# A change to a kernel

A Trainium2 kernel in raw Bass. Each change is traced through the code before it is run; then its result is given, and at the end why.

## The inputs

From the reference program:

~~~python
kernel_name = 'mk_macaron_d1_jaxref_r4_8deaf8'
~~~

The reference program's inputs, by name, type and shape:

~~~text
L0_attn_h: float32 [2, 2048, 256]
L0_attn_down_w: float32 [64, 256]
L0_attn_up_w: float32 [256, 64]
L0_attn_conv_w: float32 [3, 64, 4]
L0_attn_conv_b: float32 [3, 64]
L0_attn_Wr_w: float32 [3, 64, 64]
L0_attn_Wr_b: float32 [3, 64]
L0_attn_Wi_w: float32 [3, 64, 64]
L0_attn_Wi_b: float32 [3, 64]
L0_attn_log_a: float32 [3, 64]
L0_attn_out_w: float32 [3, 64, 64]
L0_attn_norm_w: float32 [3, 64]
L0_ffn_Wr: float32 [256, 8]
L0_ffn_br: float32 [8]
L0_ffn_ln_g: float32 [256]
L0_ffn_ln_b: float32 [256]
L0_ffn_W1: float32 [8, 256, 1024]
L0_ffn_b1: float32 [8, 1024]
L0_ffn_W2: float32 [8, 1024, 256]
L0_ffn_b2: float32 [8, 256]
~~~

## The kernel

This version passes the check below. Parts that the changes do not touch are left out, as marked.

~~~python
from contextlib import ExitStack, nullcontext
import concourse.bass as bass
from concourse import mybir
ALU = mybir.AluOpType
ACT = mybir.ActivationFunctionType
F32 = mybir.dt.float32
BF16 = mybir.dt.bfloat16
I32 = mybir.dt.int32
AX = mybir.AxisListType
ds = bass.ds
P = 128
LN_EPS = 1e-5
RMS_EPS = 1e-6
LOG1P_TERMS = 8
SUB = 24
LN_POW = [984, 1272, 1657, 1969]
LN_WIDE = [1008, 1297, 1681, 1971]
LN_LOGITS = [4080, 5161, 6816, 8377]
LN_KEEP_LOGITS = [1032, 1276, 1705, 2114]
DOWN = [4081, 5162, 6817, 8378]
KEEP_DOWN = [1033, 1278, 1707, 2115]
LN_MOMENTS = [[984, 985], [1272, 1273], [1656, 1657], [1968, 1969]]
LN_TRANSPOSE = [[3984, 4032], [5112, 5136], [6624, 6672], [8232, 8256]]
LN_KEEP = [[984, 1008], [1273, 1275], [1657, 1704], [2042, 2112]]
UP = [[5664, 5736], [7392, 7680], [8736, 8856], [10368, 10440]]
ADD = [[1417, 1440], [1850, 1874], [2209, 2211], [2593, 2616]]
SPREAD = [[4082, 5163, 6818, 8424], [4608, 5810, 7682, 9168], [5160, 6528, 8233, 9840]]
RESCALE = [[1009, 1299, 1729, 2093], [1152, 1444, 1875, 2280], [1296, 1612, 2064, 2429]]
TAP = [[1034, 1321, 1752, 2117], [1176, 1465, 1924, 2282], [1277, 1656, 2043, 2472]]
CONVOLVE = [[1032, 1344, 1752, 2137], [1153, 1464, 1877, 2304], [1298, 1680, 2066, 2472]]
GATES = [[4224, 5496, 7104, 8641], [4776, 5976, 7684, 9312], [5208, 6819, 8376, 10008]]
TANH = [[1056, 1368, 1800, 2161], [1177, 1512, 1925, 2328], [1320, 1706, 2113, 2496]]
GATE_INPUT = [[1080, 1392, 1800, 2210], [1224, 1512, 1970, 2352], [1320, 1728, 2092, 2520]]
ROOT = [[1080, 1417, 1920, 2232], [1224, 1536, 1968, 2376], [1344, 1753, 2116, 2544]]
SCAN = [[1104, 1418, 1848, 2256], [1248, 1560, 2016, 2400], [1368, 1776, 2136, 2544]]
PROJECT = [[4512, 5760, 7440, 9072], [5088, 6336, 8160, 9672], [5568, 7200, 8640, 10296]]
SQUARES = [[1128, 1440, 1922, 2280], [1272, 1608, 2040, 2424], [1369, 1801, 2160, 2592]]
NORMS = [[4560, 5808, 7681, 9120], [5113, 6480, 8208, 9792], [5616, 7248, 8688, 10344]]
RMS_ROOT = [[1129, 1464, 1923, 2281], [1274, 1609, 2041, 2448], [1416, 1921, 2162, 2593]]
INVERSE = [[1128, 1442, 1873, 2259], [1274, 1610, 2042, 2427], [1416, 1849, 2208, 2592]]
R_POW = [[None, None, 0, 72], [1464, 1968, 2280, 2640]]
R_CHOOSE = [[None, None, 48, 97], [1488, 1972, 2328, 2688]]
R_EXP = [[None, None, 72, 120], [1513, 2016, 2329, 2736]]
R_RANKS = [[None, None, 264, 552], [6096, 8088, 9408, 10968]]
R_PLACE = [[None, None, 72, 120], [1536, 2040, 2376, 2736]]
R_COUNTS = [[None, None, 408, 648], [6264, 8209, 9600, 11040]]
R_KEEP_COUNTS = [[None, None, 96, 144], [1561, 2041, 2401, 2760]]
# ... lines 48 to 51 left out
R_TURN_LOGITS = [[None, None, None, 216], [5809, 7683, 9024, 10536]]
R_MOMENTS = [[[None, None], [None, None], [None, None], [1, 49]], [[1441, 1443], [1872, 1876], [2257, 2258], [2594,
    2617]]]
R_SCATTER = [[[None, None, None, None], [None, None, None, None], [73, 120, 168, 216], [264, 312, 360, 408]],
    [[1560, 1608, 1656, 1704], [2040, 2088, 2136, 2160], [2376, 2424, 2472, 2520], [2760, 2808, 2856, 2904]]]
TABLE_PARTS = [[[None, None, None, None, None, None], [168, 216, 217, 264, 265, None]], [[1584, 1608, 1609, 1611,
    1613, 1704], [2065, 2088, 2089, 2090, 2091, 2112], [2424, 2425, 2426, 2428, 2430, 2496], [2761, 2784, 2785,
    2786, 2787, None]]]
LAYER_COLUMNS = 0
EXP_LOG_A = 0
LOG_SIGMOID = 2
def macaron_block(nc, h, down_w, up_w, conv_w, conv_b, gate_r_w, gate_r_b, gate_i_w, gate_i_b, log_a, out_w, norm_w,
                  router_w, router_b, ln_g, ln_b, w1_in, b1_in, w2_in, b2_in, out):
    NB, L, D = h.shape
    NT = NB * L // P
    NC = 4
    HC = NC // 2
    TPC = L // NC // P
    CH = L // NC
    KD = D // P
    E = router_w.shape[1]
    F = w1_in.shape[2]
    FC = F // P
    NL, DO = conv_b.shape
    T = NB * L
    NTH = NT // 2
    TH = T // 2
    FFNS = 2
    REGION = T + P
    PART = E * (P - 1)
    FULL = -(-(TH - PART) // P)
    EARLY = ((FULL,), (4, 9, 8))
    UPTO = ((1, NC - 1), tuple(range(NC)))
    FIRST = [[sum(e[:s]) for s in range(len(e) + 1)] for e in EARLY]
    TAKEN = (P * FULL, T - T // NC - PART)
    LAST = [(T - t + PART) // P for t in TAKEN]
    FIXED = (NT, NT)
    SLOTS = [FIRST[p][-1] + LAST[p] for p in range(FFNS)]
    COUNT = [list(e) + [LAST[p]] for p, e in enumerate(EARLY)]
    WITH = (FULL + E, (TH + PART) // P, (T - T // NC + PART) // P)
    PLACE = [[i + sum(b <= i for b in FIRST[0][1:]) for i in range(SLOTS[0])]]
    PLACE.append([PLACE[0][-1] + 1 + i + sum(b <= i for b in FIRST[1]) for i in range(SLOTS[1])])
    ENTRIES = max(map(max, COUNT))
    TABLES = [(p, s) for p in range(FFNS) for s in range(len(COUNT[p]))]
    EAGER = 4
    LATER = E - EAGER
    W1S = 3
    WE = KD * F
    C_MEAN, C_RS, C_GATE, C_ID = D, D + 1, D + 2, D + 3
    RW = D + 4
    RING = 5
    NJ = NB * TPC
# ... lines 104 to 108 left out
    routed = [nc.dram_tensor(f"routed_rows{f}", [E * REGION, RW], F32, kind="Internal").ap() for f in range(FFNS)]
    x_mid = nc.dram_tensor("x_middle", [T, D], F32, kind="Internal").ap()
    with ExitStack() as ctx:
        def sb(name, shape, dt=F32):
            return ctx.enter_context(nc.sbuf_tensor(name, shape, dt))
        def sem(name):
            return ctx.enter_context(nc.semaphore(name))
        def sems(name, n):
            return [sem(f"{name}{i}") for i in range(n)]
        bank = [ctx.enter_context(nc.psum_tensor(f"bank{i}", [P, 512], F32)) for i in range(8)]
# ... lines 119 to 122 left out
        rows_bcj = rows[:, :].rearrange("p (b c j w) -> p b c j w", b=NB, c=NC, j=TPC)
        ident = sb("ident", [P, P])
        wr = sb("wr", [P, KD * E])
        WC = P // (NB * KD)
# ... lines 127 to 133 left out
        NV = E * FC + 2 * KD + 5 * NL
        vec = sb("vec", [P, NV])
        V_G, V_B = E * FC, E * FC + KD
        V_CB, V_RB, V_IB, V_LA, V_NW = (E * FC + 2 * KD + i * NL for i in range(5))
        U_CB, U_RB, U_IB, U_LS, U_NW, NU = 4, 5, 6, 7, 8, 9
# ... lines 139 to 158 left out
        LARGE = NC * E * ENTRIES
# ... lines 160 to 163 left out
        NS = TPC * NB
        rms_s = sb("rms_s", [P, HC * NS])
        rms_i = sb("rms_i", [P, HC * NS])
        RAW_D = 3 * NL * P
# ... lines 168 to 210 left out
        SEG = max(max(COUNT[0][0] * 3, COUNT[1][-1], 2 * max(EARLY[1])) * E, LATER * COUNT[0][0])
# ... lines 212 to 230 left out
        res = [[sb(f"res{i}_{s}", [P, D]) for s in range(2)] for i in range(2)]
        b_in = [bank[0][:, s * D:(s + 1) * D] for s in range(2)]
        b_hid = [bank[1], bank[2]]
        b_out = [bank[3][:, s * D:(s + 1) * D] for s in range(2)]
        bk = [[bank[4], bank[5]], [bank[6], bank[7]]]
        s_par = sem("params_loaded")
        s_rt = sem("router_weights_loaded")
# ... lines 238 to 304 left out
        N_PAR = 24
        block = ctx.enter_context(nc.Block())
        def tile_of(c, b, j, lo, n):
            return rows[:, (b * NC * TPC + c * TPC + j) * RW + lo:(b * NC * TPC + c * TPC + j) * RW + lo + n]
        def column_of(c, col):
            return rows_bcj[:, :, c, :, col]
        def tables_at(p, s):
            return TABLES.index((p, s)) + 1
        def slots_used(eng, p):
            eng.wait_ge(s_tab, tables_at(p, len(COUNT[p]) - 1))
            return eng.value_load(tab_used[p][0:1, 0:1], min_val=FIXED[p], max_val=SLOTS[p])
        def routed_sem(p, c):
            return s_sc[p][c // HC] if p == 0 else s_sc[p][c]
        def turn(l, c):
            return c // HC * NL + l + 1
        def expert_of(eng, p, i):
            return eng.value_load(tab_b[p][0:1, i:i + 1], min_val=0, max_val=(E - 1) * FC)
        def has_tile(eng, used, p, i):
            return nullcontext() if i < FIXED[p] else eng.If(used > i)
        @block.sync
        def _(sp):
            def second_weights(e):
                sp.dma_start(w2[:, e * WE:(e + 1) * WE].rearrange("p (c d) -> p c d", c=FC),
                             w2_rows[e * F:(e + 1) * F, :].rearrange("(c p) d -> p c d", p=P)).then_inc(s_w, 16)
            def load_parameters():
                n_par = [0]
                def load(dst, src):
                    sp.dma_start(dst, src).then_inc(s_par, 16)
                    n_par[0] += 1
                    if n_par[0] % 6 == 0:
                        second_weights(n_par[0] // 6 - 1)
# ... lines 336 to 353 left out
            def load_x(stage, c, sequences=range(NB)):
                src = x_in if stage == 0 else x_mid
                for b in sequences:
                    t0 = (b * NC + c) * TPC
                    sp.dma_start(rows_t[:, t0:t0 + TPC, 0:D],
                                 src[t0 * P:(t0 + TPC) * P, :].rearrange("(j p) d -> p j d", p=P)
                                 ).then_inc(s_x[stage][c * NB + b], 16)
            def empty_rows(r):
                sp.dma_start(routed[r].rearrange("(e q) w -> q e w", e=E)[0:P, :, :],
                             fill[:, None, :].to_broadcast([P, E, RW])).then_inc(s_fill[r], 16)
            def second_weights_by_use(k):
                eb = sp.value_load(later[0:1, k:k + 1], min_val=EAGER * FC, max_val=(E - 1) * FC)
                sp.dma_start(w2[:, ds(eb * (WE // FC), WE)].rearrange("p (c d) -> p c d", c=FC),
                             w2_rows[ds(eb * (F // FC), F), :].rearrange("(c p) d -> p c d", p=P)).then_inc(s_wl[k], 16)
            def slot_rows(p, i):
                row = sp.value_load(tab_row[p][0:1, i:i + 1], min_val=0, max_val=E * REGION - P)
                if i >= RING:
                    sp.wait_ge(m_s[p][i % RING], i // RING * 16)
                sp.dma_start(pay[p][i % RING][:, :], routed[p][ds(row, P), :]).then_inc(m_pay[p][i % RING], 16)
            def slot_weights(p, i):
                eb = expert_of(sp, p, i)
                if i >= W1S:
                    sp.wait_ge(m_h[p], 2 * (i - W1S) + 2)
                sp.dma_start(w1[i % W1S][:, :].rearrange("p (k f) -> p k f", k=KD),
                             w1_rows[ds(eb * (D // FC), D), :].rearrange("(k p) f -> p k f", p=P)
                             ).then_inc(m_w[p][i % W1S], 16)
            def next_weights(p, i):
                if i in FIRST[p]:
                    sp.wait_ge(s_tab, tables_at(p, FIRST[p].index(i)))
                slot_weights(p, i)
            def next_rows(p, i):
                if i in FIRST[p]:
# ... lines 386 to 388 left out
                    sp.wait_ge(s_tab, tables_at(p, s))
                    for c in range(UPTO[p][s - 1] + 1 if s else 0, UPTO[p][s] + 1):
                        of_sem = NTH * 16 if p == 0 else NJ * 16
                        sp.wait_ge(routed_sem(p, c), of_sem)
                    if i:
# ... lines 394 to 399 left out
            def results_stored(p, used):
                for k in range(RING):
                    sp.wait_ge(m_s[p][k], 16 * len(range(k, used, RING)))
            def first_pass():
                n = SLOTS[0]
                for i in range(n):
                    if i + W1S == FIXED[0]:
                        used = slots_used(sp, 0)
                    if i + W1S < n:
                        with has_tile(sp, used if i + W1S >= FIXED[0] else None, 0, i + W1S):
                            next_weights(0, i + W1S)
                    if i + RING - 1 < n:
                        with has_tile(sp, used if i + W1S >= FIXED[0] else None, 0, i + RING - 3):
                            next_rows(0, i + RING - 1)
                    if i + 2 < LATER:
                        second_weights_by_use(i + 2)
                    if i == 3:
                        empty_rows(0)
                    if i == FIRST[0][1]:
                        empty_rows(1)
                    if i in WITH:
                        for j in range(i - RING, i):
                            with has_tile(sp, used if i + W1S >= FIXED[0] else None, 0, j):
                                sp.wait_ge(m_s[0][j % RING], j // RING * 16 + 16)
                        load_x(1, WITH.index(i))
            def between_passes():
                used = slots_used(sp, 0)
                for i in range(EARLY[1][0]):
                    next_rows(1, i)
                for u in range(FIXED[0], SLOTS[0] + 1):
                    with sp.If(used == u):
                        for i in range(W1S):
                            last = max(j for j in range(u) if j % W1S == i)
                            sp.wait_ge(m_h[0], 2 * last + 2)
                            next_weights(1, i)
                        results_stored(0, u)
                load_x(1, NC - 1)
            def last_pass():
                n = SLOTS[1]
                for i in range(FIXED[1] - W1S):
                    next_weights(1, i + W1S)
                    next_rows(1, i + RING - 1)
                used = slots_used(sp, 1)
                def tail(i):
                    with sp.If(used == i):
                        results_stored(1, i)
                    if i < n:
                        with sp.If(used > i):
                            next_weights(1, i)
                            if i + 2 < n:
                                next_rows(1, i + 2)
                            tail(i + 1)
                next_rows(1, FIXED[1] + 1)
                tail(FIXED[1])
# ... lines 454 to 477 left out
        def _(pool):
            g = nc.gpsimd
            g.memset(ident[:, :], 0.0)
            pool.drain()
            g.affine_select(out=ident[:, :], in_=ident[:, :], compare_op=ALU.not_equal, fill=1.0, base=0,
                            pattern=[[-1, P]], channel_multiplier=1).then_inc(s_c1, 1)
            g.memset(tri_f[:, :], 1.0)
# ... lines 485 to 511 left out
            def powers(m, c):
                pool.wait_ge(s_mv[m], c + 1)
                k = m > 0 and m == LN
                n = NJ if k else 2 * NJ
                g.tensor_tensor(inv_std[k][c % 2][:, 0:n], var_eps[k][c % 2][:, 0:n], minus_half[:, 0:n], ALU.pow
                                ).then_inc(s_pow[m], 1)
            def route(f, c, part):
                pool.wait_ge(s_ds[f], c + 1)
                for k in range(2 * part, 2 * part + 2):
                    t = (k // TPC * NC + c) * TPC + k % TPC
                    g.indirect_dma_start(
                        out=routed[f], out_offset=bass.IndirectOffsetOnAxis(ap=dest[:, t:t + 1], axis=0),
                        in_=rows[:, t * RW:(t + 1) * RW], in_offset=None,
                        bounds_check=E * REGION - 1, oob_is_err=False).then_inc(routed_sem(f, c), 16)
            last_token = pool.to_reg(T - 1)
            def store(p, i):
                pool.wait_ge(m_r[p], i + 1)
                g.indirect_dma_start(
                    out=x_out if p else x_mid,
                    out_offset=bass.IndirectOffsetOnAxis(ap=pay[p][i % RING][:, C_ID:C_ID + 1].bitcast(I32), axis=0),
                    in_=res[p][i % 2][:, :], in_offset=None, bounds_check=last_token, oob_is_err=False
                ).then_inc(m_s[p][i % RING], 16)
            def beside(at):
                for k in range(SUB * at, SUB * (at + 1)):
                    for c in range(NC):
                        if k == LN_POW[c]:
                            powers(LN, c)
                        for f, m in ((0, R1), (1, R2)):
                            if k == R_POW[f][c]:
                                powers(m, c)
                            for part in range(NJ // 2):
                                if k == R_SCATTER[f][c][part]:
                                    route(f, c, part)
            def half_through(p, i):
                pool.wait_ge(m_h[p], i * 2 + 1)
            def first_pass():
                n = SLOTS[0]
                for i in range(n + 2):
                    if i in FIRST[0][1:]:
                        beside(2 * (PLACE[0][i] - 1))
                    if i == FIXED[0]:
                        used = slots_used(pool, 0)
                    if i >= 2:
                        with has_tile(pool, used if i >= FIXED[0] else None, 0, i - 2):
                            store(0, i - 2)
                    if i < n:
                        beside(2 * PLACE[0][i])
                        with has_tile(pool, used if i >= FIXED[0] else None, 0, i):
                            half_through(0, i)
                        beside(2 * PLACE[0][i] + 1)
            def last_pass():
                n = SLOTS[1]
                for i in range(FIXED[1]):
                    if i in FIRST[1]:
                        beside(2 * (PLACE[1][i] - 1))
                    if i >= 2:
                        store(1, i - 2)
                    beside(2 * PLACE[1][i])
                    half_through(1, i)
                    beside(2 * PLACE[1][i] + 1)
                used = slots_used(pool, 1)
                def tail(i):
                    with pool.If(used == i):
                        store(1, i - 2)
                        store(1, i - 1)
                    if i < n:
                        with pool.If(used > i):
                            store(1, i - 2)
                            tail(i + 1)
                tail(FIXED[1])
# ... lines 582 to 591 left out
        def _(dve):
# ... lines 593 to 602 left out
            for n in range(NB * KD):
                last = v.tensor_copy(pick[n * WC:n * WC + E, n // KD * E:n // KD * E + E], ident[n * WC:n * WC + E, n * WC:n * WC + E])
            last.then_inc(s_c2, 1)
            dve.wait_ge(s_c1, 3)
            def moments(m, c, part):
                k = int(m == LN)
                mvs, ve = mv[k][c % 2], var_eps[k][c % 2]
                if m != R2:
                    dve.wait_ge(s_x[m][c * NB + part], 16)
                    tiles = [(part, j) for j in range(TPC)]
                else:
                    tiles = [(b, 2 * part + j) for j in range(2) for b in range(NB)]
                dve.drain()
# ... lines 616 to 629 left out
            def wide(c):
                dve.wait_ge(s_pow[LN], c + 1)
                if c >= HC:
                    dve.wait_ge(r_y[c % 2], turn(NL - 1, c - HC))
                    dve.drain()
                rs = inv_std[1][c % 2][:, 0:NJ].rearrange("p (b j) -> p j b", b=NB)
                v.tensor_copy(r_a_b[c % 2].rearrange("p (j b n) -> p j b n", b=NB, n=DO),
                              rs[:, :, :, None].to_broadcast([P, TPC, NB, DO])).then_inc(r_si[c % 2], 1)
            def centre_down():
                dve.wait_ge(s_par, 16 * N_PAR)
                raw = rec[0:DO, RAW_D:RAW_D + D]
                v.tensor_reduce(mean_d[0:DO, 0:1], raw, AX.X, ALU.add)
                dve.drain()
                v.scalar_tensor_tensor(out=raw, in0=mean_d[0:DO, 0:1].to_broadcast([DO, D]), scalar=-1.0 / D, in1=raw,
                                       op0=ALU.mult, op1=ALU.add).then_inc(s_dnc, 1)
            def centre_router():
                dve.wait_ge(s_rt, 16)
                dve.wait_ge(s_wrc, 1)
                v.scalar_tensor_tensor(out=wr_c[:, :].rearrange("p (k w) -> p k w", k=KD)[:, :, 0:E],
                                       in0=bank[3][:, None, 0:E].to_broadcast([P, KD, E]), scalar=-1.0 / D,
                                       in1=wr[:, :].rearrange("p (k e) -> p k e", k=KD), op0=ALU.mult, op1=ALU.add
                                       ).then_inc(s_wrk, 1)
            def jx(a):
                return a[:, :].rearrange("p (j e) -> p j e", e=E)
            def per_e(a):
                return a[:, None, :].to_broadcast([P, NJ, E])
            def per_j(a):
                return a[:, :, None].to_broadcast([P, NJ, E])
# ... lines 658 to 712 left out
            def keep_counts(f, c):
                dve.wait_ge(s_cnt[f], c + 1)
                v.tensor_copy(cnt_c[:, c, :], bk[c % 2][0][:, 2 * NJ * E:2 * NJ * E + E]).then_inc(s_kept[f], 1)
                dve.drain()
            def tables(f, s, part):
                n, upto = COUNT[f][s], UPTO[f][s]
                last = s + 1 == len(COUNT[f])
                c0 = 0 if f == 0 else upto
                classes = upto + 1 - c0
                kinds = classes + (1 if f and not last else 0)
                m = kinds * E
                i0 = FIRST[f][s]
                rw, tb, of = (t[f][:, i0:i0 + n] for t in (tab_row, tab_b, tab_off))
                large = m * n > SEG
                bs = (beyond_l if large else beyond_s)[:, 0:n * (m - 1)].rearrange("p (t e) -> p t e", e=m - 1)
                jp = (jump_l if large else jump_s)[:, 0:n * (m - 1)].rearrange("p (t e) -> p t e", e=m - 1)
                def by_kind(a):
                    return a[:, 0:m].rearrange("p (k e) -> p k e", e=E)
                def for_kinds(a):
                    return a[:, None, :].to_broadcast([P, kinds, E])
                if part == 0:
                    if s == 0:
                        v.memset(done[:, :], 0.0)
                        v.tensor_copy(row_done[:, :], e_base[:, :])
                        dve.drain()
                    left = (classes - 1 if not last else classes) * E
                    whole = slice(left, left + E)
                    if not last:
# ... lines 741 to 855 left out
            def layer_columns():
                dve.wait_ge(s_tpe, 1)
                v.tensor_copy(lay_l[:, :, U_CB], vec[:, V_CB:V_CB + NL])
                v.tensor_copy(lay_l[:, :, U_NW], vec[:, V_NW:V_NW + NL])
                v.tensor_scalar(lay_l[:, :, U_RB], vec[:, V_RB:V_RB + NL], 0.5, None, ALU.mult)
                v.tensor_scalar(lay_l[:, :, U_IB], vec[:, V_IB:V_IB + NL], 0.5, None, ALU.mult)
                v.scalar_tensor_tensor(out=a0, in0=la, scalar=-1.0, in1=la, op0=ALU.mult, op1=ALU.max).then_inc(s_absla, 1)
# ... lines 863 to 882 left out
            def unit(l, u):
                return lay[:, l * NU + u:l * NU + u + 1]
            def convolve(l, c):
                cc = c % 2
                seq = seq_b[cc]
                if c == 0:
                    v.memset(seq[:, 0:3], 0.0)
                else:
                    v.tensor_copy(seq[:, 0:3], past_cols[:, l * 3:l * 3 + 3])
                dve.wait_ge(r_c0[c % 2], turn(l, c))
# ... lines 893 to 900 left out
            def gate_input(l, c):
                cc = c % 2
                dve.wait_ge(r_t[c % 2], turn(l, c))
                v.scalar_tensor_tensor(out=r_ti_b[cc], in0=r_ti_b[cc], scalar=1.0, in1=r_x_b[cc], op0=ALU.add, op1=ALU.mult)
                dve.drain()
                dve.wait_ge(r_ti[c % 2], turn(l, c))
                v.tensor_scalar(r_x_b[cc], r_a_b[cc], 1.0, 0.0, ALU.subtract, ALU.min)
                dve.drain()
                v.scalar_tensor_tensor(out=r_x_b[cc], in0=r_a_b[cc], scalar=1.0, in1=r_x_b[cc], op0=ALU.add, op1=ALU.mult
                                       ).then_inc(r_q[c % 2], 1)
            def scan(l, c):
                cc = c % 2
                dve.wait_ge(r_gt[c % 2], turn(l, c))
                v.tensor_tensor(r_x_b[cc], r_x_b[cc], r_ti_b[cc], ALU.mult)
                dve.drain()
                prev = 0.0 if c == 0 else state[:, l:l + 1]
                v.tensor_tensor_scan(r_a_b[cc], r_a_b[cc], r_x_b[cc], prev, ALU.mult, ALU.add).then_inc(r_h[c % 2], 1)
                dve.drain()
                v.tensor_copy(state[:, l:l + 1], r_a_b[cc][:, CH - 1:CH])
            def inverse(l, c):
                cc = c % 2
                dve.wait_ge(r_sr[c % 2], turn(l, c))
                one = slice(cc * NS, (cc + 1) * NS)
                v.reciprocal(rms_i[:, one], rms_s[:, one])
                dve.drain()
                if l == NL - 1:
                    return
                v.tensor_copy(r_a_b[cc].rearrange("p (g n) -> p g n", n=DO), rms_i[:, one, None].to_broadcast([P, NS, DO])
                              ).then_inc(r_si[c % 2], 1)
            def rescale(l, c):
                cc = c % 2
                dve.wait_ge(r_rb[c % 2], turn(l, c))
                if l == 0:
                    dve.wait_ge(s_seq, c + 1)
                v.tensor_tensor(seq_b[cc][:, 3:3 + CH], r_ti_b[cc], bk[cc][0][:, :], ALU.mult).then_inc(r_xx[c % 2], 1)
            def add_recurrence(c, hh):
                cc = c % 2
                dve.wait_ge(s_up, c * 2 + hh + 1)
                for j in range(2):
                    for b in range(NB):
                        r = tile_of(c, b, 2 * hh + j, 0, D)
                        f = cc * NS + (2 * hh + j) * NB + b
                        last = v.scalar_tensor_tensor(out=r, in0=bk[cc][b][:, j * D:(j + 1) * D], scalar=rms_i[:, f:f + 1],
                                                      in1=r, op0=ALU.mult, op1=ALU.add)
                last.then_inc(s_add, 1)
# ... lines 946 to 984 left out
            def norm(p, i):
                dve.wait_ge(m_pay[p][i % RING], i // RING * 16 + 16)
                if i >= 2:
                    dve.wait_ge(m_xt[p], i - 1)
                a = pay[p][i % RING]
                v.tensor_scalar(mn[p][i % 2][:, :], a[:, 0:D], a[:, C_MEAN:C_MEAN + 1], a[:, C_RS:C_RS + 1],
                                ALU.subtract, ALU.mult).then_inc(m_xn[p], 1)
                token = a[:, C_ID:C_ID + 1].bitcast(I32)
                v.tensor_tensor(token, token, tab_off[p][:, i:i + 1], ALU.add)
            def activate(p, i):
                eb = expert_of(dve, p, i)
                dve.wait_ge(m_h[p], i * 2 + 2)
                for c in range(FC // 2, FC):
                    last = v.tensor_scalar(act_t[i % 2][:, c * P:(c + 1) * P], b_hid[1][:, c % 4 * P:(c % 4 + 1) * P],
                                           vec[:, ds(eb + c, 1)], 0.0, ALU.add, ALU.max)
                last.then_inc(m_a[p], 1)
# ... lines 1001 to 1013 left out
            def begin_stage(p, i):
                if i >= 2:
                    finish(p, i - 2)
                beside(2 * (PLACE[p][i] - 1))
                norm(p, i)
                norm(p, i + 1)
            def next_norm(p, i):
                if i < SLOTS[p] and i not in FIRST[p] and i - 1 not in FIRST[p]:
                    norm(p, i)
            def next_finish(p, i):
                if i >= 0 and i + 1 not in FIRST[p][1:]:
                    finish(p, i)
            def slot_in_front(p, i):
                if i in FIRST[p][1:]:
                    finish(p, i - 1)
                else:
                    next_finish(p, i - 2)
            def first_pass():
                n = SLOTS[0]
                for i in range(n + 2):
                    if i in FIRST[0][1:]:
                        begin_stage(0, i)
                    if i < FIXED[0]:
                        slot_in_front(0, i)
                        next_norm(0, i + 2)
                        beside(2 * PLACE[0][i])
                        activate(0, i)
                        beside(2 * PLACE[0][i] + 1)
                        continue
                    if i == FIXED[0]:
                        used = slots_used(dve, 0)
                    with has_tile(dve, used, 0, i - 2):
                        finish(0, i - 2)
                    if i < n:
                        if i + 2 < n:
                            with dve.If(used > i):
                                norm(0, i + 2)
                        beside(2 * PLACE[0][i])
                        with dve.If(used > i):
                            activate(0, i)
                        beside(2 * PLACE[0][i] + 1)
            def last_pass():
                n = SLOTS[1]
                for i in range(FIXED[1]):
                    if i in FIRST[1]:
                        begin_stage(1, i)
                    slot_in_front(1, i)
                    next_norm(1, i + 2)
                    beside(2 * PLACE[1][i])
                    activate(1, i)
                    beside(2 * PLACE[1][i] + 1)
                used = slots_used(dve, 1)
                def tail(i):
                    with dve.If(used == i):
                        finish(1, i - 2)
                        finish(1, i - 1)
                    if i < n:
                        with dve.If(used > i):
                            finish(1, i - 2)
                            next_norm(1, i + 2)
                            activate(1, i)
                            tail(i + 1)
                tail(FIXED[1])
# ... lines 1077 to 1100 left out
        def _(act):
            a = nc.scalar
            def parameters():
                act.wait_ge(s_tp, 1)
                a.activation(vec[:, :], bank[0][:, 0:NV], ACT.Copy).then_inc(s_tpe, 1)
                for m in range(3):
                    a.activation(rec_t[:, m * NL * P:(m + 1) * NL * P], bank[1 + m][:, 0:NL * P], ACT.Copy)
                a.activation(down_t[:, :], bank[0][:, P:P + KD * DO], ACT.Copy)
                a.activation(up_t[:, :], bank[0][:, 2 * P:2 * P + D], ACT.Copy)
                for b in range(NB):
                    last = a.activation(up_r[b * DO:(b + 1) * DO, b * E:(b + 1) * E],
                                        bank[1][b * DO:(b + 1) * DO, NL * P:NL * P + E], ACT.Copy)
                last.then_inc(s_tpe, 1)
            def exp_log_a():
                act.wait_ge(s_absla, 1)
                a.activation(logs[:, 8:8 + NL], logs[:, 0:NL], ACT.Exp, scale=-1.0).then_inc(s_expla, 1)
            def keep(m, c, part):
                for n in range(2 * part, 2 * part + 2):
                    act.wait_ge(s_tr[m], c * 4 + n + 1)
                    if n == 0 and (m, c) != (R1, 0):
                        if c == 0:
                            act.wait_ge(s_lg[R1], NC)
                        else:
                            act.wait_ge(s_lg[m], c)
                            if m == LN:
                                act.wait_ge(s_dn, c)
                    a.activation(xn_t[:, n // KD, n % KD, :], bk[c % 2][n % 2][:, :], ACT.Copy).then_inc(s_te[m], 1)
            def keep_logits(m, c):
                act.wait_ge(s_lg[m], c + 1)
                if c >= HC:
                    act.wait_ge(s_ls[m], c - 1)
                elif m == LN:
                    act.wait_ge(s_ls[R1], NC - HC + c + 1)
                a.activation(lg_t[c % 2][:, :], bk[c % 2][0][:, :], ACT.Copy).then_inc(s_lk[m], 1)
            def exponentials(f, c):
                act.wait_ge(s_ex[f], c + 1)
                a.activation(expo[c % 2][:, :], below[c % 2][:, :], ACT.Exp).then_inc(s_exd[f], 1)
            def keep_down(c):
                act.wait_ge(s_dn, c + 1)
                if c >= HC:
                    act.wait_ge(s_ls[1], c - 1)
                a.activation(r_ti_b[c % 2], bk[c % 2][1][:, :], ACT.Copy).then_inc(s_seq, 1)
            def unit(l, u):
                return lay[:, l * NU + u:l * NU + u + 1]
            def tap(l, c):
                act.wait_ge(r_xx[c % 2], turn(l, c))
                if (l, c) == (0, 0):
                    act.wait_ge(s_lsd, 1)
                a.activation(r_x_b[c % 2], seq_b[c % 2][:, 3:3 + CH], ACT.Identity, scale=unit(l, 3), bias=unit(l, U_CB)
                             ).then_inc(r_c0[c % 2], 1)
            def gates(l, c):
                cc = c % 2
                act.wait_ge(r_g[c % 2], turn(l, c))
                for b in range(NB):
                    o = NB - 1 - b
                    last = a.activation(r_ti_b[cc][b * DO:(b + 1) * DO, :], bk[cc][1][o * DO:(o + 1) * DO, :], ACT.Tanh,
                                        scale=0.5, bias=unit(l, U_IB)[o * DO:(o + 1) * DO, :])
                last.then_inc(r_t[c % 2], 1)
                a.activation(r_a_b[cc], bk[cc][0][:, :], ACT.Tanh, scale=0.5, bias=unit(l, U_RB))
                act.drain()
                a.activation(r_a_b[cc], r_a_b[cc], ACT.Exp, scale=unit(l, U_LS), bias=unit(l, U_LS)).then_inc(r_ti[c % 2], 1)
            def root(l, c):
                act.wait_ge(r_q[c % 2], turn(l, c))
                a.activation(r_x_b[c % 2], r_x_b[c % 2], ACT.Sqrt, scale=-0.25).then_inc(r_gt[c % 2], 1)
            def squares(l, c):
                cc = c % 2
                act.wait_ge(r_y[c % 2], turn(l, c))
                a.activation(r_x_b[cc], bk[cc][0][:, :], ACT.Square)
                a.activation(r_ti_b[cc], bk[cc][0][:, :], ACT.Copy, scale=unit(l, U_NW)).then_inc(r_yk[c % 2], 1)
            def rms_root(l, c):
                cc = c % 2
                act.wait_ge(r_ss[c % 2], turn(l, c))
                a.activation(rms_s[:, cc * NS:(cc + 1) * NS], bk[cc][1][:, 0:NS], ACT.Sqrt, scale=1.0 / DO,
                             bias=eps_rms[:, :]).then_inc(r_sr[c % 2], 1)
# ... lines 1175 to 1204 left out
            def affine(p, i):
                act.wait_ge(m_xt[p], i + 1)
                for k in range(KD):
                    last = a.activation(mn_t[p][i % 2][:, k * P:(k + 1) * P], b_in[i % 2][:, k * P:(k + 1) * P],
                                        ACT.Identity, scale=vec[:, V_G + k:V_G + k + 1], bias=vec[:, V_B + k:V_B + k + 1])
                last.then_inc(m_xk[p], 1)
            def activate(p, i):
                eb = expert_of(act, p, i)
                act.wait_ge(m_h[p], i * 2 + 1)
                if i >= 2:
                    act.wait_ge(m_y[p], i - 1)
                for c in range(FC // 2):
                    last = a.activation(act_t[i % 2][:, c * P:(c + 1) * P], b_hid[0][:, c * P:(c + 1) * P], ACT.Relu,
                                        bias=vec[:, ds(eb + c, 1)])
                last.then_inc(m_b[p], 1)
            def begin_stage(p, i):
                beside(2 * (PLACE[p][i] - 1))
                act.wait_ge(s_tab, tables_at(p, FIRST[p].index(i)))
                affine(p, i)
            def next_affine(p, i):
                if i < SLOTS[p] and i not in FIRST[p]:
                    affine(p, i)
            def first_pass():
                n = SLOTS[0]
                for i in range(n):
                    if i in FIRST[0][1:]:
                        begin_stage(0, i)
                    if i == FIXED[0]:
                        used = slots_used(act, 0)
                    if i < FIXED[0]:
                        next_affine(0, i + 1)
                        beside(2 * PLACE[0][i])
                        activate(0, i)
                    else:
                        with act.If(used > i):
                            next_affine(0, i + 1)
                            activate(0, i)
                    beside(2 * PLACE[0][i] + 1)
            def last_pass():
                n = SLOTS[1]
                for i in range(FIXED[1]):
                    if i in FIRST[1]:
                        begin_stage(1, i)
                    next_affine(1, i + 1)
                    beside(2 * PLACE[1][i])
                    activate(1, i)
                    beside(2 * PLACE[1][i] + 1)
                used = slots_used(act, 1)
                def tail(i):
                    if i < n:
                        with act.If(used > i):
                            next_affine(1, i + 1)
                            activate(1, i)
                            tail(i + 1)
                tail(FIXED[1])
            for part in range(2):
                keep(R1, 0, part)
            keep_logits(R1, 0)
            for part in range(2):
                keep(R1, 1, part)
            exponentials(0, 0)
            keep_logits(R1, 1)
            exponentials(0, 1)
            keep(R1, 2, 0)
            keep(R1, 2, 1)
            parameters()
            keep_logits(R1, 2)
            act.wait_ge(s_tab, 1)
            affine(0, 0)
            first_pass()
            last_pass()
        @block.tensor
        def _(pe):
            t = nc.tensor
            def parameters():
                pe.wait_ge(s_par, 16 * N_PAR)
                for k in range(KD):
                    t.matmul(bank[1][:, NL * P:NL * P + E], rec[:, RAW_D + D + k * P:RAW_D + D + (k + 1) * P],
                             wr_c[:, k * WC:k * WC + E], start=k == 0, stop=k == KD - 1)
                t.transpose(bank[0][:, 0:NV], vec_rows, ident[0:NV, 0:NV])
                for m in range(3):
                    for l in range(NL):
                        o = (m * NL + l) * P
                        t.transpose(bank[1 + m][:, l * P:(l + 1) * P], rec[:, o:o + P], ident[:, :])
                pe.wait_ge(s_dnc, 1)
                for k in range(KD):
                    t.transpose(bank[0][:, P + k * DO:P + (k + 1) * DO], rec[0:DO, RAW_D + k * P:RAW_D + (k + 1) * P],
                                ident[0:DO, 0:DO])
                for k in range(KD):
                    last = t.transpose(bank[0][:, 2 * P + k * P:2 * P + (k + 1) * P],
                                       rec[:, RAW_D + D + k * P:RAW_D + D + (k + 1) * P], ident[:, :])
                last.then_inc(s_tp, 1)
            def transposes(m, c, part):
                cc = c % 2
                pe.wait_ge(s_x[m][c * NB + part], 16)
                if part == 0:
                    if c >= HC:
                        pe.wait_ge(s_kept[m], c - 1)
                    elif m == LN:
                        pe.wait_ge(s_kept[R1], NC - HC + c + 1)
                for n in range(2 * part, 2 * part + 2):
                    if n >= 2:
                        pe.wait_ge(s_te[m], c * 4 + n - 1)
                    b, k = n // KD, n % KD
                    for j in range(TPC):
                        last = t.transpose(bk[cc][n % 2][:, j * P:(j + 1) * P], tile_of(c, b, j, k * P, P), ident[:, :])
                    last.then_inc(s_tr[m], 1)
            def router_sums():
                pe.wait_ge(s_rt, 16)
                for k in range(KD):
                    last = t.matmul(bank[3][:, 0:E], ones_f, wr[:, k * E:(k + 1) * E], start=k == 0, stop=k == KD - 1)
                last.then_inc(s_wrc, 1)
            def logits(m, c):
                pe.wait_ge(s_te[m], c * 4 + 4)
                for b in range(NB):
                    for k in range(KD):
                        n = b * KD + k
                        last = t.matmul(bk[c % 2][0][n * WC:(n + 1) * WC, :], wr_c[:, k * WC:(k + 1) * WC], xn_t[:, b, k, :],
                                        start=True, stop=True)
                last.then_inc(s_lg[m], 1)
            def turn_logits(f, c):
                cc = c % 2
                pe.wait_ge(s_lk[f], c + 1)
                if f:
                    pe.wait_ge(s_add, c * 2 + 2)
                o = bk[cc][1][:, 0:NJ * E].rearrange("p (b j e) -> p b j e", b=NB, j=TPC)
                for j in range(TPC):
                    last = t.matmul(o[:, :, j, :], lg_t[cc][:, j * P:(j + 1) * P],
                                    pick[:, :].rearrange("p (b e) -> p b e", b=NB), start=True, stop=True)
                if f:
                    for j in range(TPC):
                        last = t.matmul(bk[cc][1][:, NJ * E + j * NB * E:NJ * E + (j + 1) * NB * E],
                                        r_ti_b[cc][:, j * P:(j + 1) * P], up_r[:, :], start=True, stop=True)
                last.then_inc(s_ls[f], 1)
            def ranks(f, c):
                pe.wait_ge(s_oh[f], c + 1)
                o3 = bk[c % 2][0][:, NJ * E:2 * NJ * E].rearrange("p (e j) -> p e j", e=E)
                t.matmul(o3, tri[:, :], onehot, start=True, stop=False)
                t.matmul(o3, ones[:, :], sums_t[:, :, 0:NJ], start=False, stop=True).then_inc(s_rk[f], 1)
            def counts(f, c):
                pe.wait_ge(s_seen[f], c + 1)
                o = bk[c % 2][0][:, 2 * NJ * E:2 * NJ * E + E]
                t.matmul(o.rearrange("p (e o) -> p e o", o=1), ones[:, :], seen, start=True, stop=True).then_inc(s_cnt[f], 1)
            def down(c):
                pe.wait_ge(s_te[LN], c * 4 + 4)
                for k in range(KD):
                    for b in range(NB):
                        last = t.matmul(bk[c % 2][1][b * DO:(b + 1) * DO, :], down_t[:, k * DO:(k + 1) * DO],
                                        xn_t[:, b, k, :], start=k == 0, stop=k == KD - 1)
                last.then_inc(s_dn, 1)
            def gates(l, c):
                pe.wait_ge(r_xc[c % 2], turn(l, c))
                for m, b in ((1, 0), (1, 1), (0, 0), (0, 1)):
                    o = (m * NL + l) * P + b * DO
                    to = (b + m) % NB
                    last = t.matmul(bk[c % 2][m][to * DO:(to + 1) * DO, :], rec_t[b * DO:(b + 1) * DO, o:o + DO],
                                    r_x_b[c % 2][b * DO:(b + 1) * DO, :], start=True, stop=True)
                last.then_inc(r_g[c % 2], 1)
            def project(l, c):
                pe.wait_ge(r_h[c % 2], turn(l, c))
                o = (2 * NL + l) * P
                t.matmul(bk[c % 2][0][:, :], rec_t[:, o:o + P], r_a_b[c % 2], start=True, stop=True).then_inc(r_y[c % 2], 1)
            def norms(l, c):
                pe.wait_ge(r_yk[c % 2], turn(l, c))
                for j in range(TPC):
                    last = t.matmul(bk[c % 2][1][:, j * NB:(j + 1) * NB], r_x_b[c % 2][:, j * P:(j + 1) * P], half_sel[:, :],
                                    start=True, stop=True)
                last.then_inc(r_ss[c % 2], 1)
            def spread(l, c):
                pe.wait_ge(r_si[c % 2], turn(l, c))
                if l == 0:
                    pe.wait_ge(s_lk[LN], c + 1)
                for j in range(TPC):
                    last = t.transpose(bk[c % 2][0][:, j * P:(j + 1) * P], r_a_b[c % 2][:, j * P:(j + 1) * P], ident[:, :])
                last.then_inc(r_rb[c % 2], 1)
            def up(c, hh):
                pe.wait_ge(r_sr[c % 2], turn(NL - 1, c))
                if hh:
                    pe.wait_ge(s_add, c * 2 + 1)
                for j in range(2):
                    jj = 2 * hh + j
                    for b in range(NB):
                        last = t.matmul(bk[c % 2][b][:, j * D:(j + 1) * D],
                                        r_ti_b[c % 2][b * DO:(b + 1) * DO, jj * P:(jj + 1) * P],
                                        up_t[b * DO:(b + 1) * DO, :], start=True, stop=True)
                last.then_inc(s_up, 1)
            def beside(at):
                for k in range(SUB * at, SUB * (at + 1)):
                    for c in range(NC):
                        for part in range(2):
                            if k == LN_TRANSPOSE[c][part]:
                                transposes(LN, c, part)
                            if k == UP[c][part]:
                                up(c, part)
                            if c == NC - 1 and k == R1_TRANSPOSE[part]:
                                transposes(R1, c, part)
                        if c == NC - 1 and k == R1_LOGITS:
                            logits(R1, c)
                        if k == LN_LOGITS[c]:
                            logits(LN, c)
                        if k == DOWN[c]:
                            down(c)
                        for l in range(NL):
                            if k == SPREAD[l][c]:
                                spread(l, c)
                            if k == GATES[l][c]:
                                gates(l, c)
                            if k == PROJECT[l][c]:
                                project(l, c)
                            if k == NORMS[l][c]:
                                norms(l, c)
                        for f in range(FFNS):
                            if k == R_TURN_LOGITS[f][c]:
                                turn_logits(f, c)
                            if k == R_RANKS[f][c]:
                                ranks(f, c)
                            if k == R_COUNTS[f][c]:
                                counts(f, c)
            def in_motion(n):
                for _ in range(n):
                    t.matmul(b_hid[1][:, 0:P], ident[:, :], ident[:, :], start=True, stop=True)
            def turn_input(p, i):
                pe.wait_ge(m_xn[p], i + 1)
                if i:
                    pe.wait_ge(m_xk[p], i)
                for k in range(KD):
                    last = t.transpose(b_in[i % 2][:, k * P:(k + 1) * P], mn[p][i % 2][:, k * P:(k + 1) * P], ident[:, :])
                last.then_inc(m_xt[p], 1)
            def first_product(p, i, q):
                half = q // 2
                if q == 0:
                    pe.wait_ge(m_xk[p], i + 1)
                    pe.wait_ge(m_w[p][i % W1S], i // W1S * 16 + 16)
                if q % 2 == 0 and i:
                    pe.wait_ge(m_a[p] if half else m_b[p], i)
                for c in range(q * 2, q * 2 + 2):
                    for k in range(KD):
                        last = t.matmul(b_hid[half][:, c % 4 * P:(c % 4 + 1) * P],
                                        w1[i % W1S][:, k * F + c * P:k * F + (c + 1) * P],
                                        mn_t[p][i % 2][:, k * P:(k + 1) * P], start=k == 0, stop=k == KD - 1)
                if q % 2:
                    last.then_inc(m_h[p], 1)
            def second_product(p, i, q, eb):
                if q == 0:
                    pe.wait_ge(m_b[p], i + 1)
                    pe.wait_ge(m_a[p], i + 1)
                    if i:
                        pe.wait_ge(m_yk[p], i)
                for c in range(q * 2, q * 2 + 2):
                    last = t.matmul(b_out[i % 2], act_t[i % 2][:, c * P:(c + 1) * P],
                                    w2[:, ds(eb * (WE // FC) + c * D, D)], start=c == 0, stop=c == FC - 1)
                if q == 3:
                    last.then_inc(m_y[p], 1)
            def second_expert(p, i):
                if p == 0 and i < LATER:
                    if i == 0:
                        pe.wait_ge(s_w, 16 * EAGER)
                    pe.wait_ge(s_wl[i], 16)
                return expert_of(pe, p, i)
            def second_products(p, i):
                eb = second_expert(p, i)
                for q in range(4):
                    second_product(p, i, q, eb)
            def begin_stage(p, i):
                beside(8 * (PLACE[p][i] - 1))
                if i == 0:
                    pe.wait_ge(s_tab, tables_at(p, 0))
                    turn_input(p, i)
                else:
                    eb = second_expert(p, i - 1)
                    for q in range(4):
                        if q == 2:
                            pe.wait_ge(s_tab, tables_at(p, FIRST[p].index(i)))
                            turn_input(p, i)
                        second_product(p, i - 1, q, eb)
                        beside(8 * (PLACE[p][i] - 1) + 1 + q)
            def next_input(p, i):
                if i < SLOTS[p] and i not in FIRST[p]:
                    turn_input(p, i)
            def fixed_slot(p, i):
                if i in FIRST[p] and (p, i) != (0, 0):
                    begin_stage(p, i)
                next_input(p, i + 1)
                for q in range(4):
                    first_product(p, i, q)
                    beside(8 * PLACE[p][i] + q)
                if i in FIRST[p]:
                    for q in range(4, 8):
                        beside(8 * PLACE[p][i] + q)
                    return
                eb = second_expert(p, i - 1)
                for q in range(4):
                    second_product(p, i - 1, q, eb)
                    beside(8 * PLACE[p][i] + 4 + q)
            def first_pass():
                n = SLOTS[0]
                for i in range(FIXED[0]):
                    fixed_slot(0, i)
                used = slots_used(pe, 0)
                for i in range(FIXED[0], n + 1):
                    if i < n:
                        for h in range(2):
                            with pe.If(used > i):
                                if h == 0:
                                    next_input(0, i + 1)
                                for q in (2 * h, 2 * h + 1):
                                    first_product(0, i, q)
                            for q in (2 * h, 2 * h + 1):
                                beside(8 * PLACE[0][i] + q)
                    for h in range(2):
                        with has_tile(pe, used, 0, i - 1):
                            eb = second_expert(0, i - 1)
                            for q in (2 * h, 2 * h + 1):
                                second_product(0, i - 1, q, eb)
                        if i < n:
                            for q in (4 + 2 * h, 5 + 2 * h):
                                beside(8 * PLACE[0][i] + q)
            def last_pass():
                n = SLOTS[1]
                for i in range(FIXED[1]):
                    fixed_slot(1, i)
                used = slots_used(pe, 1)
                def tail(i):
                    with pe.If(used == i):
                        second_products(1, i - 1)
                    if i < n:
                        with pe.If(used > i):
                            next_input(1, i + 1)
                            for q in range(4):
                                first_product(1, i, q)
                            second_products(1, i - 1)
                            tail(i + 1)
                tail(FIXED[1])
            pe.wait_ge(s_c1, 1)
            in_motion(7)
            for part in range(2):
                transposes(R1, 0, part)
            pe.wait_ge(s_c2, 1)
            router_sums()
            pe.wait_ge(s_wrk, 1)
            logits(R1, 0)
            transposes(R1, 1, 0)
            turn_logits(0, 0)
            transposes(R1, 1, 1)
            logits(R1, 1)
            ranks(0, 0)
            turn_logits(0, 1)
            counts(0, 0)
            ranks(0, 1)
            transposes(R1, 2, 0)
            counts(0, 1)
            transposes(R1, 2, 1)
            parameters()
            logits(R1, 2)
            turn_logits(0, 2)
            pe.wait_ge(s_tpe, 2)
            pe.wait_ge(s_tab, 1)
            in_motion(4)
            turn_input(0, 0)
            first_pass()
            last_pass()
_INS = ["L0_attn_h", "L0_attn_down_w", "L0_attn_up_w", "L0_attn_conv_w", "L0_attn_conv_b", "L0_attn_Wr_w",
        "L0_attn_Wr_b", "L0_attn_Wi_w", "L0_attn_Wi_b", "L0_attn_log_a", "L0_attn_out_w", "L0_attn_norm_w",
        "L0_ffn_Wr", "L0_ffn_br", "L0_ffn_ln_g", "L0_ffn_ln_b", "L0_ffn_W1", "L0_ffn_b1", "L0_ffn_W2", "L0_ffn_b2"]
def kernel(**inputs):
    import numpy as _np
    import concourse.bacc as _bacc
    from concourse import mybir as _mybir
    from concourse.bass_utils import run_bass_kernel_spmd as _run
    nc = _bacc.Bacc("TRN2", target_bir_lowering=False, num_devices=1)
    arrays, args = {}, []
    for name in _INS:
        a = _np.ascontiguousarray(inputs[name])
        arrays[f"in_{name}"] = a
        args.append(nc.dram_tensor(f"in_{name}", a.shape, _mybir.dt.from_np(a.dtype), kind="ExternalInput").ap())
    x = arrays["in_L0_attn_h"]
    args.append(nc.dram_tensor("out_x", x.shape, _mybir.dt.from_np(x.dtype), kind="ExternalOutput").ap())
    macaron_block(nc, *args)
    return _run(nc, [arrays], core_ids=[0]).results[0]["out_x"]
~~~

## The check

Each version is built for the chip and then run in the instruction-level simulator with its race detector on. The run must end, and the outputs must be finite and agree with the reference within bounds. A version can fail by a data race, a semaphore race, a deadlock, NaN or inf, wrong values, a read of memory that it has not written, or a refusal by the build. The simulator fills memory that was never written with NaN and refuses most reads of bytes that still belong to an earlier tile.

## Change 1, to the kernel above

~~~diff
--- before.py
+++ after.py
@@ -1420,9 +1420,9 @@
                                 ranks(f, c)
                             if k == R_COUNTS[f][c]:
                                 counts(f, c)
-            def in_motion(n):
+            def in_motion(n, bank=None):
                 for _ in range(n):
-                    t.matmul(b_hid[1][:, 0:P], ident[:, :], ident[:, :], start=True, stop=True)
+                    t.matmul((b_hid[1] if bank is None else bank)[:, 0:P], ident[:, :], ident[:, :], start=True, stop=True)
             def turn_input(p, i):
                 pe.wait_ge(m_xn[p], i + 1)
                 if i:
@@ -1556,11 +1556,11 @@
             transposes(R1, 2, 1)
             parameters()
             logits(R1, 2)
-            turn_logits(0, 2)
+            in_motion(30, bank[5])
             pe.wait_ge(s_tpe, 2)
             pe.wait_ge(s_tab, 1)
-            in_motion(4)
             turn_input(0, 0)
+            turn_logits(0, 2)
             first_pass()
             last_pass()
 _INS = ["L0_attn_h", "L0_attn_down_w", "L0_attn_up_w", "L0_attn_conv_w", "L0_attn_conv_b", "L0_attn_Wr_w",
~~~

### Trace

1. The hunks, in order.
 - `in_motion` gains a parameter `bank=None`. Its output becomes `b_hid[1]` (bank 2) or the tensor passed, columns 0:128.
 - After `logits(R1, 2)`, `turn_logits(0, 2)` is taken out and `in_motion(30, bank[5])` put in. This touches PSUM bank 5, which is `bk[0][1]`.
 - `in_motion(4)` (bank 2) is removed.
 - `turn_logits(0, 2)` now follows `turn_input(0, 0)`. It touches `s_lk[0]`, `s_ls[0]`, `lg_t[0]`, `pick` and `bk[0][1]`.

2. Does the parameter name break a lookup? `in_motion(30, bank[5])` is evaluated in the tensor block, where `bank` is still the outer list, so the argument is the sixth PSUM tensor. Inside the helper only the parameter is visible. `in_motion(7)` passes nothing, so `b_hid[1]` is chosen as before. The conditional yields a tensor in either case, and `[:, 0:P]` slices it.

3. Are the operands legal and written? The output is [128, 128] fp32, 512 bytes inside one 2 KiB bank. Both inputs are `ident`, and `pe.wait_ge(s_c1, 1)` stands ahead of the first `in_motion`; `s_c1` is incremented by the `affine_select` that completes `ident`. `start=True` overwrites, so no stale bits matter.

4. Can the 30 matmuls collide with a reader of bank 5? The last writers are `transposes(R1, 2, part)` with cc=0, n=1 and n=3. Their reader is ACT `keep(R1, 2, part)`, `bk[c % 2][n % 2]`, which increments `s_te` per n. `logits(R1, 2)` begins with `pe.wait_ge(s_te[m], c * 4 + 4)`, that is 12, reached only after the fourth copy of c=2. `in_motion` follows that wait on the same engine. The earlier VectorE users of chunk 0's turned logits lie before `pe.wait_ge(s_kept[m], c - 1)` = 1 in `transposes(R1, 2, 0)`. That wait is met by `keep_counts(0, 0)`; `choose` itself is left out, but the preceding transposes already overwrote bank 5 behind the same wait.

5. Who touches neighbouring banks meanwhile? ACT `keep_logits(R1, 2)` reads `bk[0][0]`, bank 4. ACT `parameters()` reads banks 0 to 3. Neither is bank 5. The Trainium skill's PSUM page makes two engines in one bank and quadrant the hazard; distinct banks are clear of it.

6. What did the removed `in_motion(4)` protect? It carried no wait and no increment, and its product was never read. `pe.wait_ge(s_tpe, 2)` and `pe.wait_ge(s_tab, 1)` both stay ahead of `turn_input(0, 0)`, which writes bank 0. ACT's `parameters()` increments `s_tpe` after copying `vec` from bank 0, and again at its end, so count 2 closes every read of banks 0 to 3.

7. Can moving `turn_logits(0, 2)` make a cycle? PE now needs `s_tab` >= 1 and `m_xn[0]` >= 1 before raising `s_ls[0]` to 3. Table (0, 0) has `UPTO` 1, so it covers chunks 0 and 1. `R_CHOOSE[0][2]` is 48, and with SUB 24 that is position 2, hence slot 1 on VectorE, after `norm(0, 0)`. `R_POW[0][2]` is 0 and `R_SCATTER[0][2][0]` is 73, also past the prologue on Pool. `next_rows(0, 0)` needs `s_sc[0][0]`, fed by chunks 0 and 1. The VectorE prologue, `tables`, `choose` and `beside` are left out or partly so; the printed constants put chunk 2's consumer in slot 1.

8. Does ACT hold back `s_lk[0]` = 3? `keep_logits(R1, 2)` needs `s_lg[R1]` 3, already issued, and `s_ls[R1]` >= 1, from chunk 0. It precedes ACT's `act.wait_ge(s_tab, 1)`. ACT's `affine(0, 0)` needs `m_xt[0]` 1, raised by `turn_input(0, 0)`, which is now earlier. VectorE `activate(0, 0)` needs `m_h` 2, raised in the first slot, still after `turn_logits`. No ring forms.

9. Is `lg_t[0]` overwritten before the later read? Its next writer is `keep_logits(LN, 0)`, with `act.wait_ge(s_ls[R1], NC - HC + c + 1)` = 3, exactly the count of `turn_logits(0, 2)`. `keep_logits(R1, 3)` writes `lg_t[1]`. For bank 5, the next PE writer is `transposes(LN, 0, ...)`, behind `s_kept[R1]` >= 3.

10. Do the order and counts of `s_ls[0]` change? Increments remain chunks 0, 1, 2, then 3 from `beside` at 216, all on PE. `turn_logits` overwrites bank 5 with `start=True` after the 30 matmuls; the skill's TensorE page has matmuls complete in program order, so the dummy product cannot land last. Downstream reads only the columns rewritten.

11. Weighing: no fault found. The riskiest access is the dummy write to bank 5 against ACT's copies, closed by `pe.wait_ge(s_te[m], c * 4 + 4)`. The later release of `s_ls[0]` is the other risk, its VectorE consumer being placed by `R_CHOOSE[0][2]` = 48. The forecast is a pass, with the unseen VectorE prologue the remaining doubt.

Verdict before the run: it passes the check (chance of passing: 90 in 100).

### Result

The version passed the check.

## Why change 1 passed

A near version failed with a data race:

~~~text
PsumBankConflict: PSUM bank conflict (core 0): Activation READ(bank2) and the earlier PE WRITE(bank2) both use PSUM bank 2, partitions 0-31, and nothing orders them: the earlier instruction is PE instruction #106 and engine Activation is only synchronized with PE instructions through #95.
Prior Instruction I-15388 :  PE Matmult out=[dt.float32@bank2_set:[[512, 128], [1, 128]]] in=[dt.float32@ident_set:[[128, 128], [1, 128]], dt.float32@ident_set:[[128, 128], [1, 128]]] start_tensor_calc=True stop_tensor_calc=True tile_size=(128, 128) tile_position=(0, 0) 
[cut]
~~~

From that version to this one:

~~~diff
--- before.py
+++ after.py
@@ -1421,7 +1421,7 @@
                             if k == R_COUNTS[f][c]:
                                 counts(f, c)
-            def in_motion(n):
+            def in_motion(n, bank=None):
                 for _ in range(n):
-                    t.matmul(b_hid[1][:, 0:P], ident[:, :], ident[:, :], start=True, stop=True)
+                    t.matmul((b_hid[1] if bank is None else bank)[:, 0:P], ident[:, :], ident[:, :], start=True, stop=True)
             def turn_input(p, i):
                 pe.wait_ge(m_xn[p], i + 1)
@@ -1557,10 +1557,9 @@
             parameters()
             logits(R1, 2)
-            in_motion(26)
-            turn_logits(0, 2)
+            in_motion(30, bank[5])
             pe.wait_ge(s_tpe, 2)
             pe.wait_ge(s_tab, 1)
-            in_motion(4)
             turn_input(0, 0)
+            turn_logits(0, 2)
             first_pass()
             last_pass()
~~~

The easiest place to break is the run of 30 dummy matmuls issued before `pe.wait_ge(s_tpe, 2)`. At that point ACT's `parameters()` may still be copying banks 0 to 3, through `bank[0]` and `bank[1 + m]` with m from 0 to 2.

The near version put `in_motion(26)` there with the default output `b_hid[1]`, which is bank 2. Its message names a PE Matmult with `ident` as both inputs, writing `bank2`, against an Activation READ of bank 2 that is synchronized with PE only through #95. The reader is likely the `rec_t` copy with m = 1. The kernel before the change kept its four dummies behind `pe.wait_ge(s_tpe, 2)`.

In the passing version `in_motion(30, bank[5])` writes `bk[0][1]`. ACT's last readers of that bank are the `keep(R1, 2, part)` copies with n = 1 and 3. `logits(R1, 2)`, ahead of the dummies on PE, waits `s_te[m]` for `c * 4 + 4` = 12, so those copies are finished.

The rule is that two engines must not use one PSUM bank and quadrant unordered; it comes from the message and the PSUM skill page. `turn_logits(0, 2)` then overwrites bank 5 later on the same engine.

On a chip. No chip run of this version is shown, and a pass in the simulator leaves that open.

The trace in hindsight. The forecast was right. Steps 4 and 5 decide it: the wait for 12 on `s_te` closes bank 5, and ACT's remaining reads are in banks 0 to 4. Recounted, the waits hold: `s_kept` at 1 for `transposes(R1, 2, 0)`, `s_ls[R1]` at 1 for `keep_logits(R1, 2)` and at 3 for `keep_logits(LN, 0)`. 

Step 7 rests on left-out lines: VectorE's prologue, its `beside`, `tables` and `choose`. So does the end of step 10, "Downstream reads only the columns rewritten". The passing run settles in the simulator that the later `turn_logits(0, 2)` neither deadlocks nor feeds a wrong value. Step 6 says what count 2 of `s_tpe` guards, the order that the near version's bank 2 dummies lacked.

To carry over. When dummy matmuls are moved ahead of a wait, list which PSUM banks other engines may still be reading there, and find the earlier wait on the same queue that proves the chosen output bank free.
